# A change to a kernel

A Trainium2 kernel in raw Bass. Each change is traced through the code before it is run; then its result is given, and at the end why.

## The inputs

From the reference program:

~~~python
kernel_name = 'mk_seq_preln_d1_jaxref_r8_1d0f19'
_drawn_inputs = setup_inputs
def setup_inputs(seed: int=0):
    np.random.seed(seed)
    _w = jnp.asarray
    def _L0_attn_setup():
        import jax, jax.numpy as jnp
        import numpy as np
        B, T, D, H = (2, 256, 128, 16)
        DH = D // H
        ROPE_BASE = 10000.0
        def _rope(Xh, cos, sin):
            x0 = Xh[..., 0::2]
            x1 = Xh[..., 1::2]
            r0 = cos * x0 - sin * x1
            r1 = sin * x0 + cos * x1
            return jnp.stack((r0, r1), axis=-1).reshape(Xh.shape)
        key = jax.random.key(seed)
        ks = jax.random.split(key, 5)
        s = 1.0 / np.sqrt(D)
        return {'X': jax.random.normal(ks[0], (B, T, D), dtype=jnp.float32), 'W_q': jax.random.normal(ks[1], (D, D), dtype=jnp.float32) * s, 'W_k': jax.random.normal(ks[2], (D, D), dtype=jnp.float32) * s, 'W_v': jax.random.normal(ks[3], (D, D), dtype=jnp.float32) * s, 'W_o': jax.random.normal(ks[4], (D, D), dtype=jnp.float32) * s}
    _L0_attn_in = _L0_attn_setup()
    def _L0_ffn_setup():
        import jax, jax.numpy as jnp
        import numpy as np
        DIM = 128
        HIDDEN = 384
        SCALE = 1.0 / 127.0
        def _dequant(w_int, dtype):
            return w_int.astype(dtype) * jnp.asarray(SCALE, dtype)
        key = jax.random.key(seed)
        k_x, k_g, k_u, k_d = jax.random.split(key, 4)
        x = jax.random.normal(k_x, (4, 256, DIM), dtype=jnp.float32)
        w_gate = jax.random.randint(k_g, (HIDDEN, DIM), -127, 128, dtype=jnp.int32)
        w_up = jax.random.randint(k_u, (HIDDEN, DIM), -127, 128, dtype=jnp.int32)
        w_down = jax.random.randint(k_d, (DIM, HIDDEN), -127, 128, dtype=jnp.int32)
        return {'x': x, 'w_gate': w_gate, 'w_up': w_up, 'w_down': w_down}
    _L0_ffn_in = _L0_ffn_setup()
    _d = {'L0_attn_X': _L0_attn_in['X'], 'L0_attn_W_q': _L0_attn_in['W_q'], 'L0_attn_W_k': _L0_attn_in['W_k'], 'L0_attn_W_v': _L0_attn_in['W_v'], 'L0_attn_W_o': _L0_attn_in['W_o'], 'L0_ffn_w_gate': _L0_ffn_in['w_gate'], 'L0_ffn_w_up': _L0_ffn_in['w_up'], 'L0_ffn_w_down': _L0_ffn_in['w_down']}
    _x0 = _d['L0_attn_X']
    _d['L0_attn_X'] = jax.random.normal(jax.random.fold_in(jax.random.key(seed), 1), (4, 512, 128), dtype=_x0.dtype)
    del _x0
    return _d
def setup_inputs(seed=0):
    import zlib
    import numpy as np
    out = dict(_drawn_inputs(seed))
    spreads = {}
    factors = {}
    for name, (base, spread) in spreads.items():
        noise = np.random.default_rng([zlib.crc32(name.encode()), seed]).standard_normal(out[name].shape)
        drawn = base * np.exp(spread * noise) if base else spread * noise
        out[name] = jnp.asarray(drawn.astype(out[name].dtype))
    for name, factor in factors.items():
        out[name] = (out[name] * factor).astype(out[name].dtype)
    return out
~~~

## The kernel

This version passes the check below. Parts that the changes do not touch are left out, as marked.

~~~python
from contextlib import ExitStack
import concourse.bass as bass
from concourse import mybir
B, T, D = 4, 512, 128
H, DH = 16, 8
P = 128
NB = T // P
HID = 384
NC = HID // P
UH = 4
G = H // UH
EPS = 1e-5
SCALE = float(DH) ** -0.5
W_SCALE = 1.0 / 127.0
MASKED = -1e30
RUNS = [(3, 0), (2, 1), (1, 2)]
# ... lines 17 to 50 stand in the diff
              ["causal0", "causal1", "causal2", "k_sum", "k_rest", "root2", "max", "k_last"],
# ... lines 52 to 58 stand in the diff
    F32, BF16, I32 = mybir.dt.float32, mybir.dt.bfloat16, mybir.dt.int32
    ALU, ACT, AX = mybir.AluOpType, mybir.ActivationFunctionType, mybir.AxisListType
    x_v = X_d.rearrange("b (i p) d -> b p i d", p=P)
    out_v = out_d.rearrange("b (i p) d -> b p i d", p=P)
    q_scr = nc.dram_tensor("q_scr", [B, D, TERMS, T], BF16, kind="Internal").ap()
    k_scr = nc.dram_tensor("k_scr", [B, D, TERMS, T], BF16, kind="Internal").ap()
    ctx = ExitStack()
    with ctx:
        def sb(name, shape, dt=F32):
            return ctx.enter_context(nc.sbuf_tensor(name, shape, dt))
        def sem(name):
            return ctx.enter_context(nc.semaphore(name))
        def bank(name):
            return ctx.enter_context(nc.psum_tensor(name, [P, T], F32))
        x_sb = sb("x_sb", [P, B * NB, D])
# ... lines 74 to 85 stand in the diff
        power = sb("power", [P, B * NB])
        xn, xnT = sb("xn", [P, B * NB, D]), sb("xnT", [P, B, T])
# ... lines 88 to 102 stand in the diff
        x2, xn2, xn2T = sb("x2", [P, NB, D]), sb("xn2", [P, NB, D]), sb("xn2T", [P, T])
        th, gated = sb("th", [P, T]), sb("gated", [P, T])
        hT = sb("hT", [P, NC, T])
        nat_b = [bank(f"nat{n}") for n in range(NAT_BANKS)]
        st_b = [bank(f"st{n}") for n in range(ST_BANKS)]
        o_b = bank("o")
        m_b = [bank("misc0"), bank("misc1")]
        wo_b, x2t_b = (st_b[0], st_b[1]), (nat_b[2], o_b)
# ... lines 111 to 121 stand in the diff
        xt_done, proj_done = sem("xt_done"), sem("proj_done")
        v_done = sem("v_done")
        wo_done, x2t_done, gu_done, down_done = sem("wo_done"), sem("x2t_done"), sem("gu_done"), sem("down_done")
        picked = sem("picked")
        max_done, rot_done, const_done = sem("max_done"), sem("rot_done"), sem("const_done")
        ln1, ln2, xn_done, xn2_done = sem("ln1"), sem("ln2"), sem("xn_done"), sem("xn2_done")
        ot_done, denom_done, onat_done, oT_done = sem("ot_done"), sem("denom_done"), sem("onat_done"), sem("oT_done")
        x2_done = sem("x2_done")
        gated_done, h_done, y_done = sem("gated_done"), sem("h_done"), sem("y_done")
        dve_in = sem("dve_in")
# ... lines 132 to 188 stand in the diff
                pe.wait_ge(const_done, 1)
                pe.wait_ge(mp, n)
                pe.transpose(m_b[0][:, 0:P // 2].bitcast(BF16), m_pad[:, :], ident16[:, :]).then_inc(mt_done, 1)
            def four_T(out, src, done):
                for i in range(NB):
                    mm = pe.transpose(out[:, P * i:P * i + P], src(i), ident[:, :])
# ... lines 195 to 200 left out
            def project(b, n):
                pe.matmul(m_b[PROJ_BANK[n]][:, :], w_proj[:, n, :], xnT[:, b, :], start=True,
                          stop=True).then_inc(proj_done, 1)
# ... lines 204 to 212 stand in the diff
                for i in range(NB):
                    mm = pe.matmul(m_b[0][:, P * i:P * i + P], oT[:, P * i:P * i + P], w_proj[:, 5, :],
                                   start=True, stop=True)
                mm.then_inc(wo_done, 1)
            def xn2_T(b):
# ... lines 218 to 222 left out
            def down(b, i):
                if i == 0:
                    pe.wait_ge(h_done, NC * b + NC)
                for c in range(NC):
                    mm = pe.matmul(m_b[1][:, P * i:P * i + P], hT[:, c, P * i:P * i + P],
                                   w_ffn[:, 2, P * c:P * c + P], start=(c == 0), stop=(c == NC - 1))
                if i == NB - 1:
                    mm.then_inc(down_done, 1)
            def body(b, first, last):
                for g in range(G):
                    u = b * G + g
                    for p in range(POS):
# ... lines 235 to 244 stand in the diff
                        if p == MAX_AT:
                            if g == 0 and first:
                                pe.wait_ge(vc_done, 2)
                            if g == 0 and not first:
                                pe.wait_ge(vc_done, B)
# ... lines 250 to 311 left out
                        if turned_at(p):
                            back_, i = turned_at(p)
                            if not back_:
# ... lines 315 to 323 stand in the diff
            pe.wait_ge(clear_done, 3)
            keep_warm(0, nat_b[0])
# ... lines 326 to 331 left out
            pe.wait_ge(rot_done, 1)
            project(0, 2)
            pe.wait_ge(rot_done, 2)
            project(0, 3)
# ... lines 336 to 341 stand in the diff
                    mm = pe.matmul(pick_b[w][pair][:, :], pick[:, w, n, pair, :], parts[:, w, n, :],
                                   start=(n == 0), stop=(n == 2), skip_group_check=True)
# ... lines 344 to 356 stand in the diff
            values(1)
            body(0, True, False)
# ... lines 359 to 368 stand in the diff
                mm.then_inc(done, 1)
            for half in range(2):
                pe.wait_ge(oT_done, L + half + 1)
                for i in range(HB):
                    k = P * (HB * half + i)
                    mm = pe.matmul(wo_b[half][:, P * i:P * i + P], oT[:, k:k + P], w_proj[:, 5, :],
# ... lines 375 to 389 left out
            for half in range(2):
                pe.wait_ge(h_done, NC * (L + half + 1))
                for i in range(HB):
                    k = P * (HB * half + i)
                    for c in range(NC):
                        mm = pe.matmul(down_b[half][:, P * i:P * i + P], hT[:, c, k:k + P],
                                       w_ffn[:, 2, P * c:P * c + P], start=(c == 0), stop=(c == NC - 1))
                mm.then_inc(down_done, 1)
# ... lines 398 to 411 stand in the diff
                if step is not None:
                    last.then_inc(step, 1)
            def means(n, st, mv, step, tiles=NB):
# ... lines 415 to 417 left out
                for i in range(tiles):
                    last = dve.bn_aggr(mv(i), st(i))
# ... lines 420 to 461 left out
            def turn_back(k, n):
                dve.wait_ge(onat_done, n)
                dve.transpose(oT[:, 32 * k.start:32 * k.stop],
# ... lines 465 to 471 stand in the diff
                divide(t, ALL, 2 * b + t + 1)
            def add_x(b):
# ... lines 474 to 553 left out
            spread(lambda i: x_sb[:, NB + i, :], lambda i: stats[:, NB + i, :], None, HB)
            left(0)
# ... lines 556 to 565 stand in the diff
            with dve.Fori(1, B - 1) as b:
                body(b, False, False)
            body(B - 1, False, True)
            def half_of(t, half):
                return t[:, HT * half:HT * half + HT]
            def blocks(half):
# ... lines 572 to 578 stand in the diff
            invert(1, late, n + 1)
# ... lines 580 to 583 left out
            dve.wait_ge(stored, 16 * L)
# ... lines 585 to 608 left out
            for half in range(2):
                dve.wait_ge(down_done, L + half + 1)
                y = x2[:, blocks(half), :].rearrange("p i d -> p (i d)")
# ... lines 612 to 634 stand in the diff
                if n == 0 and not (isinstance(b, int) and b == 0):
                    act.wait_ge((scr_q, scr_k)[w], 16 * len(RUNS) * (b + 1))
                act.activation(parts[:, w, n, :], rest[:, w, :], ACT.Copy).then_inc(done, 1)
            def lay_values(b, first):
                act.wait_ge(vc_done, 1 if first else B)
# ... lines 640 to 650 stand in the diff
            def tanh(b, c):
                act.wait_ge(gu_done, 2 * (NC * b + c) + 1)
                act.activation(th[:, :], m_b[0][:, :], ACT.Tanh, scale=0.5).then_inc(tanh_done, 1)
            def body(b, first, last):
                for g in range(G):
                    u = b * G + g
                    for p in range(POS):
# ... lines 658 to 673 left out
                        if g >= 2 and first and p == ACT_AT["v"]:
                            v_copy(g)
# ... lines 676 to 687 stand in the diff
            heads_i = ident[:, 0:UH * DH].rearrange("p (a s i) -> p a s i", a=2, s=2)
            for t, both in enumerate(terms):
                for w in range(2):
# ... lines 691 to 698 stand in the diff
            act.wait_ge(c_in, 16)
            act.activation(mask16[:, :], mask, ACT.Copy).then_inc(const_done, 1)
# ... lines 701 to 713 stand in the diff
            body(0, True, False)
# ... lines 715 to 722 stand in the diff
            for half in range(2):
# ... lines 724 to 731 left out
        def _(pool):
            def wait(signal, n):
                if not isinstance(n, int):
                    n = pool.to_reg(n)
                    pool.wait_ge(clear_done, 1)
                pool.wait_ge(signal, n)
            def split_max(u, g):
                wait(max_done, NN * (u + 1))
                if not (isinstance(u, int) and u == 0):
                    wait(mt_done, u)
                pool.tensor_copy(m_parts[:, 0, :], m_row[:, g % 2, :]).then_inc(mp, 1)
                wait(mp, MP * u + 1)
                pool.tensor_tensor(m_rest[:, :], m_row[:, g % 2, :], m_parts[:, 0, :], ALU.subtract).then_inc(mp, 1)
                wait(mp, MP * u + 2)
                pool.tensor_copy(m_parts[:, 1, :], m_rest[:, :]).then_inc(mp, 1)
# ... lines 747 to 758 stand in the diff
                    wait(rot_done, 4 * b + 2 * w + 2)
                    if not (isinstance(b, int) and b == 0):
                        wait(done, n)
                    pool.tensor_tensor(q, rot[:, 2 * w, :], rot[:, 2 * w + 1, :], ALU.add).then_inc(done, 1)
# ... lines 763 to 798 left out
            def clear(t, value=0.0):
                pool.memset(t, value).then_inc(clear_done, 1)
            clear(power[:, :], -0.5)
# ... lines 802 to 820 stand in the diff
                wait(split[0], 2 * n + 2)
# ... lines 822 to 836 left out
        def _(sp):
            def store_run(b, w, run, rows=slice(0, D)):
                n, part = RUNS[run]
                t = sum(m for m, _ in RUNS[:run])
                src = (parts[rows, w, part:part + 1, :].broadcast_to([rows.stop - rows.start, n, T]) if w
                       else parts[rows, w, 0:n, :])
                sp.dma_start((q_scr, k_scr)[w][b, rows, t:t + n, :], src).then_inc((scr_q, scr_k)[w], 16)
            def scratch(b, w):
# ... lines 845 to 869 stand in the diff
                n = 16 * (b + 1) if isinstance(b, int) else sp.to_reg(16 * (b + 1))
                sp.wait_ge(c_in, 16)
# ... lines 872 to 890 stand in the diff
            sp.dma_start(ident[:, :], ident_d).then_inc(id_in, 16)
            sp.dma_start(w_proj[:, :, :], w_proj_d).then_inc(w_in, 16)
            sp.dma_start(const[:, :], const_d).then_inc(c_in, 16)
# ... lines 894 to 902 stand in the diff
                store_run(0, 1, 0, rows)
                sp.wait_ge(split[0], SPLIT)
                for run in range(len(RUNS)):
                    store_run(0, 0, run, rows)
                sp.wait_ge(split[1], 4)
# ... lines 908 to 917 stand in the diff
            body(B - 1, False, True)
            for half in range(2):
                k = slice(HB * half, HB * half + HB)
                sp.wait_ge(y_done, L + half + 1)
                sp.dma_start(out_v[L, :, k, :], x2[:, k, :]).then_inc(stored, 16)
            sp.wait_ge(stored, 16 * (L + 2))
def kernel(**inputs):
# ... lines 925 to 928 left out
    def turned(name, order=None):
        w = np.asarray(inputs[name])
# ... lines 931 to 938 stand in the diff
    angle = np.arange(T, dtype=np.float32)[None, :] * theta.astype(np.float32)[:, None]
    row = (np.arange(D) % DH) // 2
    sign = np.where(np.arange(D) % 2 == 0, -1.0, 1.0).astype(np.float32)[:, None]
    cos, sin = np.cos(angle)[row].astype(np.float32), (np.sin(angle)[row] * sign).astype(np.float32)
    arrays = {
        "x": np.ascontiguousarray(inputs["L0_attn_X"]),
# ... lines 945 to 951 stand in the diff
            for n, a in arrays.items()]
    args.append(nc.dram_tensor("out_0", (B, T, D), mb.dt.float32, kind="ExternalOutput").ap())
# ... lines 954 to 956 left out
~~~

## The check

Each version is built for the chip and then run in the instruction-level simulator with its race detector on. The run must end, and the outputs must be finite and agree with the reference within bounds. A version can fail by a data race, a semaphore race, a deadlock, NaN or inf, wrong values, a read of memory that it has not written, or a refusal by the build. The simulator fills memory that was never written with NaN and refuses most reads of bytes that still belong to an earlier tile. The race detector takes semaphore waits and drains, with what follows from them, as order. Queue order serves between TensorE's matmuls and transposes, except in the row-tile case below; on another engine it does not order a compute instruction's write after an earlier compute instruction's read, whatever the distance. It also counts as data races, when nothing orders them, two engines on one PSUM bank and 32-partition quadrant, reads included; two matmuls from different row tiles of one tiling mode into one bank and quadrant; and two Pool instructions in which different Q7 cores both read or both write the same 16 partitions, the cores being counted from each operand's start partition. A wait on an engine's compute instruction covers its earlier compute instructions. Most reads of SBUF or PSUM bytes last written under another tensor's name are refused, padding included.

## Change 1, to the kernel above

~~~diff
--- before.py
+++ after.py
@@ -17,34 +17,43 @@
 TERMS = sum(n for n, _ in RUNS)
 XR = TERMS * DH
 MR = 3
-NAT = [(3, a, 1) for a in range(4)] + [(2, a, 1) for a in range(4)] + [(1, 0, 2), (1, 2, 2), (0, 0, 4)]
-STS = ([[(a, 0, 0)] for a in range(4)] + [[(a, 1, 0), (a, 3, 384)] for a in range(4)]
-       + [[(2 * p, 2, 0), (2 * p + 1, 2, 256)] for p in range(2)])
+HP = H // 2
+GP = UH // 2
+Q = 64
+QB = T // Q
+NAT = ([[(j, a, 1)] for j in range(7, 3, -1) for a in range(GP)] + [[(3, 0, GP)], [(2, 0, GP)],
+       [(1, 0, GP), (0, 0, GP)]])
+STS = ([[(a, QB - kb, 0)] * (kb > 0) + [(a, kb, Q * kb)] for a in range(GP) for kb in range(4)]
+       + [[(0, 4, 0), (1, 4, T // 2)]])
 NN, NS = len(NAT), len(STS)
 def back(seq, k):
     return next(d for d in range(1, len(seq)) if seq[k - d] == seq[k])
 NAT_BANKS, ST_BANKS = 3, 2
 NAT_SEQ = [k % NAT_BANKS for k in range(G * NN)]
-ST_SEQ = [i % ST_BANKS for _ in range(G) for i in range(NS)]
+ST_SEQ = [k % ST_BANKS for k in range(G * NS)]
 PLACE = {(a, kb): (n, c) for n, pieces in enumerate(STS) for a, kb, c in pieces}
+SLOT = [0, 1, 2, 1]
 WARM = [14, 8]
 POS = 11
 HB, HT = NB // 2, T // 2
 SQ = T // 32
 PROJ_BANK = [1, 0, 1, 0]
 ST_AT = 7
-PV_AT = 8
-PV_ORDER = (0, 1, 3, 2)
+ST_STEP = (0, 1, 2, 4, 5, 6, 7, 9, 10)
+PV_AT = (8, 10)
+PV_RUNS = [(0, 1, 2), (3, 7, 6, 5, 4)]
 MAX_AT = 2
 def turned_at(p):
-    if p >= ST_AT:
-        return 0, p - ST_AT
-    return (1, p + POS - ST_AT) if p + POS - ST_AT < NS else None
-PE_AT = {"q": (0, 0), "q_swap": (0, 4), "k": (0, 6), "k_swap": (0, 10), "w_o": (1, 4), "xn2_T": (2, 2), "gate0":
+    for i in range(NS):
+        if ST_AT + ST_STEP[i] in (p, p + POS):
+            return (ST_AT + ST_STEP[i]) // POS, i
+    return None
+LATE = [i for i in range(NS) if ST_AT + ST_STEP[i] >= POS]
+PE_AT = {"q": (0, 0), "q_swap": (0, 4), "k": (0, 6), "k_swap": (0, 10), "w_o": (1, 5), "xn2_T": (2, 2), "gate0":
          (2, 4), "up0": (2, 6), "gate1": (2, 8), "up1": (2, 8), "gate2": (3, 0), "up2": (3, 1), "down0": (3, 4),
          "down1": (3, 5), "down2": (3, 5), "down3": (3, 8), "xn_T": 0, "v": 6}
-DVE_AT = {"q": (0, 0), "q_swap": (0, 5), "k": (0, 6), "turn1": (0, 8), "k_swap": (0, 10), "norm1": (0, 9),
-          "back": (1, 1), "add_x": (1, 5), "spread": (1, 6), "means": (1, 7), "centre0": (1, 10), "centre1": (1,
+DVE_AT = {"q": (0, 0), "q_swap": (0, 5), "k": (0, 6), "turn1": (1, 0), "k_swap": (0, 10), "norm1": (1, 1),
+          "back": (1, 3), "add_x": (1, 6), "spread": (1, 7), "means": (1, 8), "centre0": (1, 10), "centre1": (1,
           10), "gate0": (2, 5), "up0": (2, 5), "gate1": (2, 5), "up1": (2, 8), "turn0": (2, 10), "gate2": (3,
           0), "up2": (3, 1), "add_y": (3, 5), "norm0": (3, 7)}
 POOL_ORDER = [["causal0", "causal1", "causal2", "q_sum", "q_rest", "q_last", "max"],
@@ -52,7 +61,7 @@
               ["causal0", "causal1", "causal2", "max"],
               ["causal0", "causal1", "causal2", "max"]]
 STAGES = ["sum", "rest", "last"]
-ACT_AT = {"max": 2, "q0": (0, 8), "q1": (0, 10), "values": (0, 9), "k0": (1, 8), "k1": (1, 10), "xn2_T": (2, 2),
+ACT_AT = {"max": 2, "q0": (0, 8), "q1": (0, 10), "values": (1, 0), "k0": (1, 8), "k1": (1, 10), "xn2_T": (2, 2),
           "tanh0": (2, 4), "tanh1": (2, 6), "tanh2": (3, 0), "xn_T": 4, "v": 6}
 def layer_kernel(nc, X_d, w_proj_d, w_ffn_d, ident_d, const_d, out_d):
     PROJ_TURN = sorted(range(4), key=lambda n: PE_AT[("q", "q_swap", "k", "k_swap")[n]])
@@ -74,12 +83,13 @@
         w_proj = sb("w_proj", [P, 6, D])
         w_int = sb("w_int", [P, 3, HID], I32)
         w_ffn = sb("w_ffn", [P, 3, HID])
-        const = sb("const", [P, 2 * T + P])
-        cos, sin, mask = const[:, 0:T], const[:, T:2 * T], const[:, 2 * T:2 * T + P]
+        const = sb("const", [P, 2 * T + Q])
+        cos, sin, mask = const[:, 0:T], const[:, T:2 * T], const[:, 2 * T:2 * T + Q]
         ident, ident16 = sb("ident", [P, P]), sb("ident16", [P, P], BF16)
-        mask16 = sb("mask16", [P, P], BF16)
+        mask16 = sb("mask16", [P, Q], BF16)
         minus, zeros = sb("minus", [P, T], BF16), sb("zeros", [P, T], BF16)
-        qx, kx = sb("qx", [P, H, T], BF16), sb("kx", [P, H, T], BF16)
+        qx, kx = sb("qx", [P, HP, T], BF16), sb("kx", [P, HP, T], BF16)
+        qs, ks = sb("qs", [P, 2 * GP, QB, 2, Q], BF16), sb("ks", [P, 2 * GP, QB, 2, Q], BF16)
         stats, mean_var = sb("stats", [P, B * NB, 6]), sb("mean_var", [P, B * NB, 2])
         rstd = sb("rstd", [P, B * NB])
         stats2, mean_var2, rstd2 = sb("stats2", [P, NB, 6]), sb("mean_var2", [P, NB, 2]), sb("rstd2", [P, NB])
@@ -88,15 +98,15 @@
         rot = sb("rot", [P, 4, T])
         rest = sb("rest", [P, 2, T])
         parts = sb("parts", [P, 2, 3, T], BF16)
-        v_nat = sb("v_nat", [P, B, NB, D])
-        v_aug = sb("v_aug", [P, NB, H, 32])
+        v_nat = sb("v_nat", [P, B, QB, HP, DH])
+        v_aug = sb("v_aug", [P, QB, HP, 32])
         pick = sb("pick", [P, 2, 3, 2, P], BF16)
         m_row = sb("m_row", [P, 2, UH * NB])
         m_rest = sb("m_rest", [P, UH * NB])
         m_pad = sb("m_pad", [P, P], BF16)
         m_parts = m_pad[:, 0:3 * UH * NB].rearrange("p (c m) -> p c m", c=3)
         mT = sb("mT", [3 * UH * NB, P], BF16)
-        pT = sb("pT", [P, 2, NS, T])
+        pT = sb("pT", [P, 3, NS, T])
         o_tok, o_nat = sb("o_tok", [P, 2, SQ, 2, 2 * DH]), sb("o_nat", [P, SQ, 2, 2, DH])
         denom = sb("denom", [P, 2, SQ, 2])
         oT = sb("oT", [P, T])
@@ -111,11 +121,12 @@
         gu_b = [(m_b[1], m_b[0], nat_b[0]), (nat_b[1], st_b[0], st_b[1])]
         down_b = x2t_b
         L = B - 1
-        pick_b = [(st_b[0], st_b[1]), (nat_b[2], o_b)]
+        pick_b = [(o_b, m_b[1]), (st_b[0], st_b[1])]
         x0_in, x_in, w_in, wi_in = sem("x0_in"), sem("x_in"), sem("w_in"), sem("wi_in")
         c_in, id_in = sem("c_in"), sem("id_in")
         ones_in, scr_q, scr_k = sem("ones_in"), sem("scr_q"), sem("scr_k")
-        heads_in = [sem("heads0_in"), sem("heads8_in"), sem("heads12_in")]
+        q_in, k_in = [sem("q_in0"), sem("q_in1")], [sem("k_in0"), sem("k_in1")]
+        qs_in, ks_in = [sem("qs_in0"), sem("qs_in1")], [sem("ks_in0"), sem("ks_in1")]
         m_in = [sem("m_in0"), sem("m_in1")]
         stored = sem("stored")
         nat_done, st_done, pv_done, mt_done = sem("nat_done"), sem("st_done"), sem("pv_done"), sem("mt_done")
@@ -132,57 +143,69 @@
         act_in, pick_set = sem("act_in"), sem("pick_set")
         exp_done, mtc_done, xtc_done, vc_done = sem("exp_done"), sem("mtc_done"), sem("xtc_done"), sem("vc_done")
         x2tc_done, tanh_done = sem("x2tc_done"), sem("tanh_done")
-        qx_clear = sem("qx_clear")
+        qs_clear = sem("qs_clear")
         clear_done, mp, mask_done = sem("clear_done"), sem("mp"), sem("mask_done")
         split = [sem("split_q"), sem("split_k")]
         va_done, rs1_done, rs2_done = sem("va_done"), sem("rs1_done"), sem("rs2_done")
-        MASKS = 5
-        CLEARED = 9
+        MASKS = 6
+        CLEARED = 11
         MP, SPLIT = 4, 5
+        def loads(b, g):
+            return 2 * b + (0, 1, 1, 2)[g]
         block = ctx.enter_context(nc.Block())
         @block.tensor
         def _(pe):
             def nat_step(u, g, i):
-                j, a0, n = NAT[i]
-                w = P * (j + 1)
                 out = nat_b[NAT_SEQ[g * NN + i]]
                 ago = back(NAT_SEQ, g * NN + i)
                 if not (isinstance(u, int) and u * NN + i < ago):
                     pe.wait_ge(max_done, u * NN + i + 1 - ago)
-                o3 = out[:, 0:n * w].rearrange("p (a k) -> p a k", a=n)
-                pe.matmul(o3[:, :, P * j:w], ident16[:, :],
-                          mask16[:, :].unsqueeze(1).broadcast_to([P, n, P]) if n > 1 else mask16[:, :].unsqueeze(1),
-                          start=True, stop=False, skip_group_check=True)
-                for a in range(n):
-                    h = UH * g + a0 + a
-                    mm = pe.matmul(o3[:, a, :], qx[:, h, P * j:P * j + P], kx[:, h, 0:w],
-                                   start=False, stop=True, skip_group_check=True)
+                c, o3 = 0, []
+                for j, a0, n in NAT[i]:
+                    w = Q * (j + 1)
+                    o3.append(out[:, c:c + n * w].rearrange("p (a k) -> p a k", a=n))
+                    c += n * w
+                for m, (j, a0, n) in enumerate(NAT[i]):
+                    pe.matmul(o3[m][:, :, Q * j:Q * j + Q], ident16[:, :],
+                              mask16[:, :].unsqueeze(1).broadcast_to([P, n, Q]) if n > 1 else mask16[:, :].unsqueeze(1),
+                              start=(m == 0), stop=False, skip_group_check=True)
+                for m, (j, a0, n) in enumerate(NAT[i]):
+                    for a in range(n):
+                        mm = pe.matmul(o3[m][:, a, :],
+                                       qs[:, GP * (g % 2) + a0 + a, j, :, :].rearrange("p s r -> p (s r)"),
+                                       kx[:, GP * g + a0 + a, 0:Q * j + Q],
+                                       start=False, stop=True, skip_group_check=True)
                 mm.then_inc(nat_done, 1)
             def st_step(u, b, g, i):
                 if i == 0:
-                    pe.wait_ge(m_in[g % 2], 16 * (G // 2 * b + g // 2 + 1))
+                    first = isinstance(b, int) and b == 0
+                    if first and g == 0:
+                        pe.wait_ge(act_in, 9)
+                        pe.wait_ge(ones_in, 32)
+                    else:
+                        pe.wait_ge(ks_in[g % 2], 32 * loads(b, g))
+                    pe.wait_ge(m_in[g % 2], 32 * (G // 2 * b + g // 2 + 1))
                 ago = back(ST_SEQ, g * NS + i)
                 if not (isinstance(u, int) and u * NS + i < ago):
                     pe.wait_ge(exp_done, u * NS + i + 1 - ago)
                 for a, kb, c in STS[i]:
-                    h = UH * g + a
-                    mm = pe.matmul(st_b[ST_SEQ[g * NS + i]][:, c:c + T - P * kb], kx[:, h, P * kb:P * kb + P],
-                                   qx[:, h, P * kb:T], start=True, stop=True)
+                    mm = pe.matmul(st_b[ST_SEQ[g * NS + i]][:, c:c + T - Q * kb],
+                                   ks[:, GP * (g % 2) + a, kb, :, :].rearrange("p s r -> p (s r)"),
+                                   qx[:, GP * g + a, Q * kb:T], start=True, stop=True)
                 mm.then_inc(st_done, 1)
-            def pv_step(u, g, kb, b, first):
-                need = {0: 1, 1: 2, 3: 3, 2: 5}[kb]
-                pe.wait_ge(mask_done, u * MASKS + need)
-                if kb == 0 and g == 0:
+            def pv_step(b, t, kb):
+                need = 6 if kb == 4 else 4
+                pe.wait_ge(mask_done, MASKS * (G * b + 2 * t + 1) + need)
+                if kb == 0 and t == 0:
                     pe.wait_ge(va_done, b + 1)
-                if kb == 0 and g % 2 == 0 and not (first and g == 0):
-                    pe.wait_ge(ot_done, 2 * b + g // 2)
-                for a in range(UH):
-                    n, c = PLACE[a, kb]
-                    mm = pe.matmul(o_b[32 * a:32 * a + 32, P * kb:T], v_aug[:, kb, UH * g + a, :],
-                                   pT[:, g % 2, n, c:c + T - P * kb],
-                                   start=(g % 2 == 0 and kb == 0), stop=(g % 2 == 1 and kb == 2),
-                                   skip_group_check=True)
-                if kb == 2:
+                if kb == 0 and not (isinstance(b, int) and b == 0 and t == 0):
+                    pe.wait_ge(ot_done, 2 * b + t)
+                for a in range(2 * GP):
+                    n, c = PLACE[a % GP, kb]
+                    mm = pe.matmul(o_b[32 * a:32 * a + 32, Q * kb:T], v_aug[:, kb, 2 * GP * t + a, :],
+                                   pT[:, SLOT[2 * t + a // GP], n, c:c + T - Q * kb],
+                                   start=(kb == 0), stop=(kb == PV_RUNS[-1][-1]), skip_group_check=True)
+                if kb == PV_RUNS[-1][-1]:
                     mm.then_inc(pv_done, 1)
             def max_T(u):
                 n = MP * (u + 1) if isinstance(u, int) else pe.to_reg(MP * (u + 1))
@@ -204,9 +227,10 @@
             def values(b):
                 if b:
                     pe.wait_ge(vc_done, b)
-                for i in range(NB):
-                    mm = pe.matmul(m_b[0][:, P * i:P * i + P], xnT[:, b, P * i:P * i + P], w_proj[:, 4, :],
-                                   start=True, stop=True)
+                for kb in range(QB):
+                    for s in range(2):
+                        mm = pe.matmul(m_b[0][Q * s:Q * s + Q, Q * kb:Q * kb + Q], xnT[:, b, Q * kb:Q * kb + Q],
+                                       w_proj[:, 4, Q * s:Q * s + Q], start=True, stop=True)
                 mm.then_inc(v_done, 1)
             def w_o(b):
                 pe.wait_ge(oT_done, b + 1)
@@ -235,10 +259,9 @@
                         if not (last and g == G - 1):
                             ng = (g + 1) % G
                             nb_ = b + 1 if g == G - 1 else b
-                            if p == 0 and ng != 1:
-                                pe.wait_ge(heads_in[max(0, ng - 1)], 48 * nb_ + 32)
-                            if p == 0 and first and g == 0:
-                                pe.wait_ge(heads_in[0], 32)
+                            if p == 0:
+                                pe.wait_ge(k_in[ng % 2], 32 * loads(nb_, ng))
+                                pe.wait_ge(qs_in[ng % 2], 32 * loads(nb_, ng))
                             nat_step(u + 1, ng, p)
                         if first and g == 3 and p == 0:
                             pe.wait_ge(const_done, 3)
@@ -315,9 +338,10 @@
                                 st_step(u, b, g, i)
                             elif not (first and g == 0):
                                 st_step(u - 1, b, (g - 1) % G, i)
-                        if p == PV_AT and not (first and g == 0):
-                            for kb in PV_ORDER:
-                                pv_step(u - 1, (g - 1) % G, kb, b - 1 if g == 0 else b, first if g else False)
+                        for run in range(2):
+                            if p == PV_AT[run] and g % 2 == 0 and not (first and g == 0):
+                                for kb in PV_RUNS[run]:
+                                    pv_step(b if g else b - 1, 0 if g else 1, kb)
             def keep_warm(n, out):
                 for i in range(WARM[n]):
                     pe.matmul(out[:, :], minus[:, 0:P], minus[:, :], start=True, stop=True)
@@ -336,6 +360,7 @@
             pe.wait_ge(rot_done, 4)
             values(0)
             pe.wait_ge(pick_set, 1)
+            pe.wait_ge(rot_done, 4)
             for w, n in ((0, 0), (1, 0), (0, 1), (0, 2), (1, 1), (1, 2)):
                 pe.wait_ge(split[w], min(2 * n + 2, SPLIT))
                 for pair in range(2):
@@ -344,13 +369,13 @@
                 if n == 2:
                     mm.then_inc(picked, 1)
             pe.wait_ge(const_done, 2)
-            pe.wait_ge(ones_in, 32)
+            pe.wait_ge(act_in, 3)
             for i in range(NN):
-                a = NAT[i][1] + NAT[i][2] - 1
-                pe.wait_ge(act_in, a + 1 if a < 2 else a + 3)
-                pe.wait_ge(dve_in, min(a, 1) + 1)
+                if i == 1:
+                    pe.wait_ge(dve_in, 3)
                 nat_step(0, 0, i)
                 if i == 8:
+                    pe.wait_ge(act_in, 5)
                     xn_T(1)
             pe.wait_ge(xtc_done, 2)
             pe.wait_ge(vc_done, 1)
@@ -359,10 +384,11 @@
             with pe.Fori(1, B - 1) as b:
                 body(b, False, False)
             body(B - 1, False, True)
-            for i in range(POS - ST_AT, NS):
+            for i in LATE:
                 st_step(B * G - 1, L, G - 1, i)
-            for kb in PV_ORDER:
-                pv_step(B * G - 1, G - 1, kb, L, False)
+            for run in PV_RUNS:
+                for kb in run:
+                    pv_step(L, 1, kb)
             def turn_half(out, src, half, done):
                 for i in range(HB):
                     mm = pe.transpose(out[:, P * i:P * i + P], src(HB * half + i), ident[:, :])
@@ -398,14 +424,17 @@
         @block.vector
         def _(dve):
             def row_max(u, g, i):
-                j, a0, n = NAT[i]
-                w = P * (j + 1)
                 dve.wait_ge(nat_done, u * NN + i + 1)
                 if i == 0 and not (isinstance(u, int) and u < 2):
                     dve.wait_ge(mp, MP * (u - 1))
-                dve.reduce_max(m_row[:, g % 2, NB * a0 + j:NB * (a0 + n - 1) + j + 1:NB],
-                               nat_b[NAT_SEQ[g * NN + i]][:, 0:n * w].rearrange("p (a k) -> p a k", a=n),
-                               AX.X).then_inc(max_done, 1)
+                c = 0
+                for j, a0, n in NAT[i]:
+                    w = Q * (j + 1)
+                    last = dve.reduce_max(m_row[:, g % 2, QB * a0 + j:QB * (a0 + n - 1) + j + 1:QB],
+                                          nat_b[NAT_SEQ[g * NN + i]][:, c:c + n * w].rearrange("p (a k) -> p a k", a=n),
+                                          AX.X)
+                    c += n * w
+                last.then_inc(max_done, 1)
             def spread(src, st, step, tiles=NB):
                 for i in range(tiles):
                     last = dve.bn_stats(st(i), src(i))
@@ -465,7 +494,7 @@
                               o_nat[:, k, :, :, :].rearrange("p k t s e -> p (k t s e)")).then_inc(oT_done, 1)
             ALL = slice(0, SQ)
             def turn_pair(b, t):
-                dve.wait_ge(pv_done, G * b + 2 * t + 2)
+                dve.wait_ge(pv_done, 2 * b + t + 1)
                 turn(t, ALL)
             def normalise(b, t):
                 invert(t, ALL, 2 * b + t + 1)
@@ -556,10 +585,14 @@
             spread(lambda i: x_sb[:, NB + HB + i, :], lambda i: stats[:, NB + HB + i, :], ln1, HB)
             left(1)
             means1(NB, NB, 1)
+            def blocks_of(w, a, s):
+                return pick_b[w][a][Q * s:Q * s + XR, :].rearrange("p (j r) -> p j r", j=QB)
+            dve.wait_ge(qs_clear, 1)
+            dve.wait_ge(picked, 1)
+            for s in range(2):
+                dve.tensor_copy(qs[Q * s:Q * s + XR, 1, :, s, :], blocks_of(0, 1, s)).then_inc(dve_in, 1)
             dve.wait_ge(picked, 2)
-            dve.wait_ge(clear_done, 7)
-            for s in range(2):
-                dve.tensor_copy(kx[0:XR, s, :], pick_b[1][0][64 * s:64 * s + XR, :]).then_inc(dve_in, 1)
+            dve.tensor_copy(kx[:, 1, :], pick_b[1][1][:, :]).then_inc(dve_in, 1)
             for i in range(NN):
                 row_max(0, 0, i)
             body(0, True, False)
@@ -572,7 +605,7 @@
                 return slice(HB * half, HB * half + HB)
             early, late = slice(0, SQ // 2), slice(SQ // 2, SQ)
             n = 2 * L + 2
-            dve.wait_ge(pv_done, G * B)
+            dve.wait_ge(pv_done, 2 * B)
             turn(1, early)
             turn(1, late)
             invert(1, early, n)
@@ -612,23 +645,26 @@
                 dve.tensor_tensor(y, down_b[half][:, 0:HT], y, ALU.add).then_inc(y_done, 1)
         @block.scalar
         def _(act):
-            def exp_step(u, g, i):
+            def exp_step(u, b, g, i):
                 act.wait_ge(st_done, u * NS + i + 1)
-                if i == 0 and not (isinstance(u, int) and u < 2):
-                    act.wait_ge(pv_done, u - 1)
-                w = 512
-                act.activation(pT[:, g % 2, i, 0:w], st_b[ST_SEQ[g * NS + i]][:, 0:w], ACT.Exp, scale=SCALE).then_inc(exp_done, 1)
+                b0 = isinstance(b, int) and b == 0
+                if i == 0 and not (b0 and g < 3):
+                    act.wait_ge(pv_done, 2 * b + (-1, 0, 0, 1)[g])
+                if i == 0 and b0 and g == 2:
+                    act.wait_ge(const_done, 3)
+                act.activation(pT[:, SLOT[g], i, :], st_b[ST_SEQ[g * NS + i]][:, :], ACT.Exp,
+                               scale=SCALE).then_inc(exp_done, 1)
             def copy_out(dst, src, wait, n, done):
                 act.wait_ge(wait, n)
                 act.activation(dst, src, ACT.Copy).then_inc(done, 1)
             def max_rows(u, b, g):
                 if not (isinstance(u, int) and u == 0):
-                    act.wait_ge(m_in[(g - 1) % 2], 16 * (G // 2 * b + (g + 1) // 2))
+                    act.wait_ge(m_in[(g - 1) % 2], 32 * (G // 2 * b + (g + 1) // 2))
                 copy_out(mT[:, :], m_b[0][0:3 * UH * NB, 0:P // 2].bitcast(BF16), mt_done, u + 1, mtc_done)
             def xn_T(b):
                 copy_out(xnT[:, b, :], m_b[1][:, :], xt_done, b + 1, xtc_done)
             def v_copy(b):
-                copy_out(v_nat[:, b, :, :].rearrange("p i d -> p (i d)"), m_b[0][:, :], v_done, b + 1, vc_done)
+                copy_out(v_nat[:, b, :, :, :].rearrange("p k h e -> p (k h e)"), m_b[0][:, :], v_done, b + 1, vc_done)
             def cast(b, w, n):
                 done = split[w]
                 act.wait_ge(done, SPLIT * b + 2 * n + 1)
@@ -640,11 +676,12 @@
                 if first:
                     act.wait_ge(clear_done, CLEARED)
                 else:
-                    act.wait_ge(pv_done, G * b)
-                va = v_aug[:, :, :, :].rearrange("p k (t s a) e -> p (k t) s a e", t=2, s=2)
-                vn = v_nat[:, :, :, :].rearrange("p b k (t s a e) -> p b (k t) s a e", t=2, s=2, a=UH)
+                    act.wait_ge(pv_done, 2 * b)
+                va = v_aug[:, :, :, :].rearrange("p k h e -> p (k h) e")
+                vn = v_nat[:, :, :, :, :].rearrange("p b k h e -> p b (k h) e")
                 for s in range(2):
-                    last = act.activation(va[:, :, s, :, 16 * s:16 * s + DH], vn[:, b, :, s, :, :], ACT.Copy)
+                    rows = slice(Q * s, Q * s + Q)
+                    last = act.activation(va[rows, :, 16 * s:16 * s + DH], vn[rows, b, :, :], ACT.Copy)
                 last.then_inc(va_done, 1)
             def xn2_T(b):
                 copy_out(xn2T[:, :], m_b[1][:, :], x2t_done, b + 1, x2tc_done)
@@ -676,12 +713,13 @@
                         if turned_at(p):
                             back_, i = turned_at(p)
                             if not back_:
-                                exp_step(u, g, i)
+                                exp_step(u, b, g, i)
                             elif not (first and g == 0):
-                                exp_step(u - 1, (g - 1) % G, i)
+                                exp_step(u - 1, b, (g - 1) % G, i)
             act.wait_ge(clear_done, 2)
-            act.activation(qx[:, :, :].bitcast(F32), zeros[:, :].bitcast(F32).unsqueeze(1).broadcast_to([P, H, T // 2]),
-                           ACT.Copy).then_inc(qx_clear, 1)
+            act.activation(qs[:, :, :, :, :].rearrange("p (h m) j s r -> p (h m) (j s r)", m=1).bitcast(F32),
+                           zeros[:, :].bitcast(F32).unsqueeze(1).broadcast_to([P, 4 * GP, T // 2]),
+                           ACT.Copy).then_inc(qs_clear, 1)
             act.wait_ge(id_in, 16)
             act.wait_ge(clear_done, 4)
             terms = [(m, part) for n, part in RUNS for m in range(n)]
@@ -691,8 +729,11 @@
                     to = pick[:, w, both[w], :, :].rearrange("p a (s c) -> p a s c", s=2)
                     last = act.activation(to[:, :, :, DH * t:DH * t + DH], heads_i, ACT.Copy)
             last.then_inc(pick_set, 1)
-            def row_copy(w, a):
-                act.activation((qx, kx)[w][0:XR, a, :], pick_b[w][a // 2][64 * (a % 2):64 * (a % 2) + XR, :],
+            def moving(w, a):
+                act.activation((qx, kx)[w][:, a, :], pick_b[w][a][:, :], ACT.Copy).then_inc(act_in, 1)
+            def stationary(w, a, s):
+                act.activation((qs, ks)[w][Q * s:Q * s + XR, a, :, s, :],
+                               pick_b[w][a][Q * s:Q * s + XR, :].rearrange("p (j r) -> p j r", j=QB),
                                ACT.Copy).then_inc(act_in, 1)
             act.activation(ident16[:, :], ident[:, :], ACT.Copy).then_inc(const_done, 1)
             xn_T(0)
@@ -701,13 +742,19 @@
             for w in range(2):
                 for n in range(2):
                     cast(0, w, n)
-            act.wait_ge(qx_clear, 1)
+            act.wait_ge(qs_clear, 1)
             act.wait_ge(picked, 1)
-            for a in range(UH):
-                row_copy(0, a)
+            for s in range(2):
+                stationary(0, 0, s)
             act.wait_ge(picked, 2)
-            for a in range(2, UH):
-                row_copy(1, a)
+            moving(1, 0)
+            act.wait_ge(dve_in, 3)
+            for a in range(GP):
+                moving(0, a)
+            act.wait_ge(clear_done, 8)
+            for a in range(GP):
+                for s in range(2):
+                    stationary(1, a, s)
             v_copy(0)
             xn_T(1)
             v_copy(1)
@@ -715,8 +762,8 @@
             with act.Fori(1, B - 1) as b:
                 body(b, False, False)
             body(B - 1, False, True)
-            for i in range(POS - ST_AT, NS):
-                exp_step(B * G - 1, G - 1, i)
+            for i in LATE:
+                exp_step(B * G - 1, L, G - 1, i)
             def half_of(t, half):
                 return t[:, HT * half:HT * half + HT]
             copy_out(half_of(xn2T, 0), x2t_b[0][:, 0:HT], x2t_done, L + 1, x2tc_done)
@@ -747,12 +794,20 @@
                 wait(mp, MP * u + 3)
                 pool.tensor_tensor(m_parts[:, 2, :], m_rest[:, :], m_parts[:, 1, :], ALU.subtract).then_inc(mp, 1)
             def causal(u, g, n):
-                lo, hi, cols, need = [(0, 4, [0], 4), (4, 8, [0, 384], 8), (8, 10, [0, 256], 10)][n]
-                wait(exp_done, NS * u + need)
-                for c in cols:
-                    v = pT[:, g % 2, lo:hi, c:c + P]
-                    pool.affine_select(out=v, in_=v, compare_op=ALU.is_ge, fill=0.0, base=0,
-                                       pattern=[[0, hi - lo], [1, P]], channel_multiplier=-1).then_inc(mask_done, 1)
+                slot = pT[:, SLOT[g], :, :]
+                if n < 2:
+                    flat = slot[:, 4 * n:4 * n + 5, :].rearrange("p n c -> p (n c)")[:, 0:4 * (T + Q)]
+                    views = [flat.rearrange("p (m r) -> p m r", m=4)[:, :, 0:Q], slot[:, 4 * n + 1:4 * n + 4, 0:Q]]
+                else:
+                    views = [slot[:, 8, :].rearrange("p (a c) -> p a c", a=2)[:, :, 0:Q]]
+                wait(exp_done, NS * u + (4, 8, 9)[n])
+                for s in range(2):
+                    for v in views:
+                        rows = v[Q * s:Q * s + Q]
+                        last = pool.affine_select(out=rows, in_=rows, compare_op=ALU.is_ge, fill=0.0, base=0,
+                                                  pattern=[[0, v.shape[1]], [1, Q]], channel_multiplier=-1)
+                    last.then_inc(mask_done, 1)
+                    wait(mask_done, MASKS * u + 2 * n + s + 1)
             def split_rot(b, w, stage):
                 q, p3, done, n = rest[:, w, :], parts[:, w], split[w], SPLIT * b
                 if stage == 0:
@@ -802,19 +857,18 @@
             clear(zeros[:, :])
             clear(minus[:, :], -1.0)
             clear(pick[:, :, :, :, :].rearrange("p w n a c -> p (w n a c)").bitcast(F32))
-            kf = kx[:, :, :].rearrange("p h t -> p (h t)").bitcast(F32)
             clear(m_pad[:, :].bitcast(F32))
-            clear(kf[:, 0:H * T // 4])
+            clear(kx[:, GP:HP, :].rearrange("p h t -> p (h t)").bitcast(F32))
+            clear(qx[:, GP:HP, :].rearrange("p h t -> p (h t)").bitcast(F32))
             pool.wait_ge(clear_done, 1)
             root(0, mean_var[:, 0:NB, 1], rstd[:, 0:NB], ln1, rs1_done)
             wait(xn_done, 1)
-            clear(kf[:, H * T // 4:H * T // 2])
+            clear(ks[:, :, :, :, :].rearrange("p h j s r -> p (h j s r)").bitcast(F32))
             clear(v_aug[:, :, :, :])
-            pool.wait_ge(clear_done, CLEARED - 1)
-            va = v_aug[:, :, :, :].rearrange("p k (t s a) e -> p (k t) s a e", t=2, s=2)
+            pool.wait_ge(clear_done, CLEARED - 2)
             for s in range(2):
-                last = pool.memset(va[:, :, s, :, 16 * s + DH:16 * s + DH + 1], 1.0)
-            last.then_inc(clear_done, 1)
+                clear(v_aug[Q * s:Q * s + Q, :, :, 16 * s + DH:16 * s + DH + 1], 1.0)
+                pool.wait_ge(clear_done, CLEARED - 1 + s)
             wait(rot_done, 2)
             pool.tensor_tensor(rest[:, 0, :], rot[:, 0, :], rot[:, 1, :], ALU.add).then_inc(split[0], 1)
             for n in range(2):
@@ -845,25 +899,31 @@
                 sp.wait_ge(split[w], SPLIT * (b + 1))
                 for run in range(len(RUNS)):
                     store_run(b, w, run)
-            LOADS = [(0, 8, 1), (8, 12, 2), (12, 16, 3)]
-            def load(b, t, w):
-                h0, h1, g = LOADS[t]
-                if isinstance(b, int) and b == 0:
-                    n = 16 * len(RUNS) * (min(t, 1) + 1)
-                    h0 = UH if t == 0 else h0
+            def load(u, b, g, w):
+                n = 16 * len(RUNS) * (1 if isinstance(b, int) and b == 0 and g == 1 else b + 2)
+                sp.wait_ge((scr_q, scr_k)[w], n)
+                h0 = UH * g
+                for s in range(2):
+                    sp.dma_start((qx, kx)[w][Q * s:Q * s + XR, GP * g:GP * g + GP, :],
+                                 (q_scr, k_scr)[w][b, DH * h0:DH * (h0 + UH)].rearrange(
+                                     "(h s i) t c -> s (i t) h c", s=2, i=DH)[s]
+                                 ).then_inc((q_in, k_in)[w][g % 2], 16)
+            def spread(u, b, g, w):
+                if w and not (isinstance(u, int) and u < 2):
+                    sp.wait_ge(st_done, NS * (u - 1))
                 else:
-                    n = 16 * len(RUNS) * (b + 2)
-                    if w == 0:
-                        sp.wait_ge(st_done, NS * (G * (b - 1) + g + 1))
-                        sp.dma_start(qx[XR:XR + MR, h0:h1, :], zeros[0:3 * (h1 - h0), :]).then_inc(heads_in[t], 16)
-                dst, scr, done = ((qx, q_scr, scr_q), (kx, k_scr, scr_k))[w]
-                sp.wait_ge(done, n)
-                sp.dma_start(dst[0:XR, h0:h1, :],
-                             scr[b, DH * h0:DH * h1].rearrange("(h i) t c -> (i t) h c", i=DH)
-                             ).then_inc(heads_in[t], 16)
+                    sp.wait_ge((q_in, k_in)[w][g % 2], 32 * loads(b, g))
+                for s in range(2):
+                    rows = slice(Q * s, Q * s + XR)
+                    sp.dma_start((qs, ks)[w][rows, GP * (g % 2):GP * (g % 2) + GP, :, s, :].rearrange(
+                                     "p h j r -> p (h j) r"),
+                                 (qx, kx)[w][rows, GP * g:GP * g + GP, :].rearrange("p h (j r) -> p (h j) r", r=Q)
+                                 ).then_inc((qs_in, ks_in)[w][g % 2], 16)
             def max_rows(u, g):
                 sp.wait_ge(mtc_done, u + 1)
-                sp.dma_start(qx[XR:XR + MR, UH * g:UH * g + UH, :], mT[:, :]).then_inc(m_in[g % 2], 16)
+                for s in range(2):
+                    sp.dma_start(qx[Q * s + XR:Q * s + XR + MR, GP * g:GP * g + GP, :],
+                                 mT[:, Q * s:Q * s + Q]).then_inc(m_in[g % 2], 16)
             def store(b):
                 sp.wait_ge(y_done, b + 1)
                 sp.dma_start(out_v[b], x2[:, :, :]).then_inc(stored, 16)
@@ -872,19 +932,22 @@
                 sp.wait_ge(stored, n)
             def body(b, first, last):
                 for g in range(G):
-                    max_rows(b * G + g, g)
-                    if g == 0 and not first:
-                        load(b, 2, 0)
-                        load(b, 2, 1)
+                    u = b * G + g
                     if g == 1 and not last:
                         scratch(b + 1, 0)
                     if g == 2 and not last:
                         scratch(b + 1, 1)
-                        load(b + 1, 0, 0)
-                        load(b + 1, 0, 1)
-                    if g == 3 and not last:
-                        load(b + 1, 1, 0)
-                        load(b + 1, 1, 1)
+                    nb, ng = (b, g + 2) if g < 2 else (b + 1, g - 2)
+                    two_on = g < 2 or not last
+                    if two_on:
+                        load(u + 2, nb, ng, 0)
+                    max_rows(u, g)
+                    if two_on:
+                        load(u + 2, nb, ng, 1)
+                    if not (first and g == 0) and not (last and g == 3):
+                        spread(u + 1, b if g < 3 else b + 1, (g + 1) % G, 1)
+                    if two_on:
+                        spread(u + 2, nb, ng, 0)
                     if g == 3 and not first:
                         store(b - 1)
             sp.dma_start(x_sb[:, 0:NB, :], x_v[0]).then_inc(x0_in, 16)
@@ -894,9 +957,10 @@
             sp.dma_start(x_sb[:, NB:B * NB, :].rearrange("p (b i) d -> p b i d", b=B - 1),
                          X_d[1:B].rearrange("b (i p) d -> p b i d", p=P)).then_inc(x_in, 16)
             sp.dma_start(w_int[:, :, :], w_ffn_d).then_inc(wi_in, 16)
-            sp.wait_ge(clear_done, 7)
-            sp.dma_start(kx[XR:XR + MR, 0:8, :], minus[0:24, :]).then_inc(ones_in, 16)
-            sp.dma_start(kx[XR:XR + MR, 8:16, :], minus[0:24, :]).then_inc(ones_in, 16)
+            sp.wait_ge(clear_done, 8)
+            for s in range(2):
+                sp.dma_start(ks[Q * s + XR:Q * s + XR + MR, :, :, s, :].rearrange("p h j r -> p (h j) r"),
+                             minus[0:6 * GP, :]).then_inc(ones_in, 16)
             for t in range(2):
                 rows = slice(32 + 32 * t, 64 + 64 * t)
                 sp.wait_ge(split[1], 2)
@@ -908,10 +972,13 @@
                 store_run(0, 1, 1, rows)
                 sp.wait_ge(split[1], SPLIT)
                 store_run(0, 1, 2, rows)
-                sp.wait_ge(qx_clear, 1)
-                for part in ((0,), (1, 2))[t]:
-                    load(0, part, 0)
-                    load(0, part, 1)
+                if t == 0:
+                    for w in range(2):
+                        load(1, 0, 1, w)
+                    sp.wait_ge(qs_clear, 1)
+                    for w in range(2):
+                        spread(1, 0, 1, w)
+            sp.wait_ge(act_in, 5)
             body(0, True, False)
             with sp.Fori(1, B - 1) as b:
                 body(b, False, False)
@@ -931,8 +998,9 @@
         return np.ascontiguousarray((w if order is None else w[order]).T)
     swap = np.arange(D) ^ 1
     q, k = "L0_attn_W_q", "L0_attn_W_k"
-    heads = np.arange(D).reshape(2, 2, UH, DH).transpose(2, 0, 1, 3).reshape(D)
-    proj = [turned(q), turned(q, swap), turned(k), turned(k, swap), turned("L0_attn_W_v"),
+    heads = np.arange(D).reshape(2, UH, 2, DH).transpose(1, 0, 2, 3).reshape(D)
+    firsts = np.arange(D).reshape(HP, 2, DH).transpose(1, 0, 2).reshape(D)
+    proj = [turned(q), turned(q, swap), turned(k), turned(k, swap), turned("L0_attn_W_v", firsts),
             turned("L0_attn_W_o")[heads]]
     down = turned("L0_ffn_w_down").reshape(NC, P, D).transpose(1, 0, 2).reshape(P, HID)
     theta = np.float32(10000.0) ** (np.float32(-2.0) * np.arange(DH // 2, dtype=np.float32) / np.float32(DH))
@@ -945,7 +1013,7 @@
         "w_proj": np.ascontiguousarray(np.stack(proj, axis=1)),
         "w_ffn": np.ascontiguousarray(np.stack([turned("L0_ffn_w_gate"), turned("L0_ffn_w_up"), down], axis=1)),
         "ident": np.eye(P, dtype=np.float32),
-        "const": np.concatenate([cos, sin, np.triu(np.full((P, P), MASKED, np.float32), 1)], axis=1),
+        "const": np.concatenate([cos, sin, np.tile(np.triu(np.full((Q, Q), MASKED, np.float32), 1), (2, 1))], axis=1),
     }
     nc = bacc.Bacc("TRN2", target_bir_lowering=False, num_devices=1)
     args = [nc.dram_tensor(f"in_{n}", a.shape, mb.dt.from_np(a.dtype), kind="ExternalInput").ap()
~~~

### Trace

1. Hunks in order.
 - Constants: head pairs fill 128 partitions, 64-row blocks; new `NAT`, `STS`, `SLOT`, `ST_STEP`, `PV_RUNS`, step tables.
 - Buffers: `const`, `mask16`, `qx`, `kx` shrink; `qs`, `ks` are new; `v_nat`, `v_aug`, `pT` are reshaped.
 - `pick_b` moves to o/misc1 and st0/st1; new semaphores; `MASKS` 6, `CLEARED` 11.
 - TensorE: `nat_step`, `st_step`, `pv_step`, `values`, start-up waits, tail.
 - VectorE: `row_max`, start-up copies, `pv_done` counts.
 - ScalarE: `exp_step`, 32-counts on `m_in`, `lay_values`, the `qs` clear, `moving`/`stationary`.
 - Pool: `causal`, clears, ones.
 - SP: `load`, `spread`, `max_rows`, ones rows, body order.
 - Host: `heads`, `firsts`, tiled mask.

2. Shapes. `NAT` has 8 single entries (widths 512 to 320), then 512, 384 and 256+128=384: NN=11=POS. `STS` has nine entries: kb=0 is 512; kb 7+1 is 64+448; 6+2 is 128+384; 5+3 is 192+320; the last is 256+256. Every one fills 512, so exp of the whole bank reads written data. `m_row` index 8a+j reaches 15 of 16. Closed.

3. Two pieces in one nat bank: does `start=(m == 0)` lose the second mask? All mask matmuls precede the head matmuls. The first clears the bank's bits, so the second mask overwrites clear columns and the heads then add or overwrite. This follows the Trainium skill's PSUM page. Closed.

4. Finite padding. `qs` and `ks` are zero off their blocks, but 0 times NaN would show. `moving` copies all 128 rows for pairs 0 and 1, and `pick` has zero columns at 48–63. Pool clears `kx[:, GP:HP]` and `qx[:, GP:HP]`. VectorE copies `kx[:, 1, :]` whole. Closed.

5. Clear counts: power 1, zeros 2, minus 3, pick 4, m_pad 5, kx 6, qx 7, ks 8, v_aug 9, ones 10 and 11. SP and ScalarE wait for 8; `CLEARED - 2` is 9. The memset starting at partition 64 changes the Q7 core mapping, but `wait_ge(clear_done, CLEARED - 1 + s)` and the wait before it separate the pair. Closed.

6. Start-up banks. Pick w=0 writes misc1 after rot_done 4. act_in: stationary q gives 1, 2; moving k 3; moving q 4, 5; stationary k 6–9. VectorE reads misc1 then st1 (dve_in 1–3). ScalarE reads st0 meanwhile and takes misc1 only after `act.wait_ge(dve_in, 3)`: no shared bank. `xn_T(1)` overwrites misc1 after act_in 5; the first st step waits for 9. Nat step 0 needs pair 0 only (act_in 3), steps from 1 on wait for dve_in 3. Closed.

7. `qs` clear on ScalarE. The output is [P,4,8,2,64] bf16 → [P,4,1024] → fp32 [P,4,512]. The input is [P,8,256]. Both hold 2048 elements per partition, and all are zero, so any walk gives the right bytes. Would the builder refuse unequal shapes? The printed lines do not show a rule, and the Trainium skill does not say that dims of the two operands must match. This stays a residual risk, not a finding.

8. Loads. `loads`: g0 2b, g1 2b+1, g2 2b+1, g3 2b+2; b=0,g1 gives 32, b=0,g2 gives 32, b=1,g0 gives 64, each from two DMAs of 16. Scratch counts: batch 0 totals 96, its group 1 needs 48 (rows 32–63, stored at t=0); batch 1 totals 144 = 48·3. They match.

9. `spread(U, …, 1)` for U≥2 waits only `st_done` ≥ 9(U−1), not `k_in`. Does it read `kx` before its load lands? The ninth st step of unit U−2 is issued in unit U−1 at p=6, after TensorE's `pe.wait_ge(k_in[ng % 2], …)` at p=0 for unit U. So that count implies the load. U=2: st_done 9 follows the k_in wait in unit 1. It also covers the last reader of the same `ks` half. Closed.

10. The query half of `load(u+2)` now precedes `max_rows(u)`. It overwrites group (g+2)%4, last read by unit u−2's st steps. SP had waited in unit u−1 for st_done 9(u−1), which covers unit u−2. For u=2, the wait was st_done 9. `spread(u+2, …, 0)` overwrites the `qs` half read by nat(u); mtc_done u+1 implies max_done and so nat_done for it. Closed.

11. Cycle? In unit u SP waits st_done 9u; TensorE's last such step, at p=6, needs m_in of u−1 and earlier exps, among others. TensorE p=0 needs `qs` for u+1, spread at the end of SP's unit u−1. Scratch q at g=1 needs `q_last`, in Pool's g=0 list; scratch k at g=2 needs `k_last` of g=1. No cycle in these. The added `const_done` 3 wait in `exp_step` at g=2 has its third increment in unprinted lines, so it cannot be closed.

12. `max_rows`: destination 3×2×512=3072, source 48×64=3072, both ordered part, pair, block, row. Both readers count 32. Ones rows: 3·32·64=6144=12·512. Closed.

13. `pT` slots. g0 waits 2b−1, g1 and g2 wait 2b, g3 waits 2b+1. Slot 1 passes from g=3 of b−1 (freed by pair 1, issued at g=0 p 8/10) to g=1, then to g=3 after pair 0's PV at g=2. Every wait precedes its exp at p=7. Closed.

14. Causal. Flat offsets 0, 576, 1152, 1728 are diagonal blocks 0–3; `[4n+1:4n+4, 0:Q]` are blocks 7, 6, 5; the last view is block 4. Six increments per unit. Each half starting at partition 64 is separated by the `mask_done` wait. PV waits 4, and 6 for kb=4, of the second unit. Closed.

15. Values and head order. `firsts` puts even heads in columns 0–63; `values` writes them to partitions 0–63. PV row 32a+16s+e is head 8t+2a+s; `heads` gives (a,t,s,e). Each quadrant's kb=0 start covers all 512 columns. Closed.

16. Space. Main tensors: 77.7 KB up to the small statistics and xn/xnT; 38.6 KB more through the mT group; pT 55296; the remaining 24.8 KB. About 196.4 KB against about 212,800 B usable. Closed.

17. The riskiest new access is the `kx` read by `spread` without `k_in`, closed by st_done 9(U−1) behind TensorE's `k_in` wait. What remains open is the unequal view shapes of the `qs` clear and the unseen producer of const_done 3. No printed line leads either to a failure, so a pass is the forecast.

Verdict before the run: it passes the check (chance of passing: 71 in 100).

### Result

The version passed the check.

## Why change 1 passed

A near version failed with a data race:

~~~text
PsumBankConflict: PSUM bank conflict (core 0): Activation READ(misc1) and the earlier DVE READ(misc1) both use PSUM bank 7, partitions 0-31, and nothing orders them: the earlier instruction is DVE instruction #28 and engine Activation is only synchronized with DVE instructions through #23.
Prior Instruction I-1744 : DVE TensorCopy wait:S[picked]>=1 out=[dt.bfloat16@qs_set+1024:[[4096, 48], [128, 8], [1, 64]]] in=[dt.float32@misc1_set:[[512, 48], [1, 512]]]  update:S[dve_in]++1
Current Instruction I-2465 : ACT Activation out=[dt.bfloat16@qx_set+512:[[4096, 128], [1, 512]]] in=[dt.float32@misc1_set:[[512, 128], [1, 512]], 0, 1, 0] func=ActivationFunctionType.Copy  update:S[act_in]++1
~~~

From that version to this one:

~~~diff
--- before.py
+++ after.py
@@ -749,4 +749,5 @@
             act.wait_ge(picked, 2)
             moving(1, 0)
+            act.wait_ge(dve_in, 3)
             for a in range(GP):
                 moving(0, a)
~~~

The place that could most easily break is the start-up unpacking of misc1, which `pick_b = [(o_b, m_b[1]), (st_b[0], st_b[1])]` makes the bank of query pair 1. VectorE copies it into `qs` in two halves. ScalarE copies the same bank into `qx` in `moving(0, 1)`. Apart from `qs_clear`, which comes before both, the two wait only for `picked`, so nothing else orders these two reads.

`act.wait_ge(dve_in, 3)`, placed after `moving(1, 0)`, does. The two `qs` copies raise `dve_in` to 1 and 2, and the `kx[:, 1, :]` copy from st1 raises it to 3. The wait therefore covers both VectorE reads of misc1. It also covers the st1 read, before `stationary(1, 1, s)` reads st1. Meanwhile `moving(1, 0)` reads st0, which VectorE does not touch there.

The near version lacks only that wait. Its message names DVE #28, with output `qs_set+1024` on 48 partitions (pair 1, s=0), and I-2465, with output `qx_set+512` (a=1). Activation was synchronized with VectorE only through #23.

The deciding rule is stated by the check and the message, and the Trainium skill's PSUM page agrees: two engines may not use one bank and 32-partition quadrant unordered, two reads included. That page measured such colliding reads on trn2 as an error with mostly wrong data. This kernel's own collision on a chip is not run.

The trace in hindsight. The forecast was right. Step 6 decided it: it listed VectorE's and ScalarE's reads of misc1, counted `dve_in` to 3 and named the wait that the near version lacks. Step 17 ranked the `kx` read in `spread` as the riskiest access; the near run shows that the misc1 pair in step 6 also hangs on a single line. The pass settles two doubts for this build and simulator: the unequal view shapes of the `qs` clear in step 7, with 2048 fp32 elements on each side, and the third `const_done` increment in step 11, whose producer stands in left-out lines. Step 11's absence of a cycle rested partly on unprinted lines too.

To carry over. When a change has two engines copy out of one PSUM bank, list every reader of that bank by engine and find a wait that orders them; a shared wait on the producer leaves the two reads unordered, and read against read counts as a conflict.
